# Hand-synchronised five-engine kernel for a three-layer compressed interaction network: symmetric-pair products, on-chip folding of the later layers' weights, split-precision matmuls

A Trainium2 kernel in raw Bass, reviewed for correctness before it was run.

## The reference

~~~python
import numpy as np
import jax
import jax.numpy as jnp
def _softmax(x, axis=-1):
    return jax.nn.softmax(x, axis=axis)
def _gelu(x):
    return jax.nn.gelu(x, approximate=True)
def _silu(x):
    return jax.nn.silu(x)
def _sigmoid(x):
    return jax.nn.sigmoid(x)
def _layernorm(x, axis=-1, eps=1e-05):
    m = jnp.mean(x, axis=axis, keepdims=True)
    v = jnp.var(x, axis=axis, keepdims=True)
    return (x - m) / jnp.sqrt(v + eps)
def _scatter_add(tgt, idx, src, axis=0):
    return tgt.at[idx].add(src)
def _segment_sum(src, seg, n):
    return jax.ops.segment_sum(src, seg, n)
kernel_name = 'mk_rec_standalone_d1_rec_r8_704400'
def setup_inputs(seed: int=0):
    np.random.seed(seed)
    _w = jnp.asarray
    def _rec_inputs():
        import jax
        import jax.numpy as jnp
        _rk = jax.random.key(seed)
        r_inputs = -0.00103678 + 1.00048 * jax.random.normal(jax.random.fold_in(_rk, 1), (512, 40, 16), jnp.float32)
        return r_inputs
    r_inputs = _rec_inputs()
    def _L0_rec_setup():
        import jax, jax.numpy as jnp
        import numpy as np
        B, M, D = (256, 40, 16)
        UNITS = [100, 100, 100]
        W_SCALE = 0.05
        key = jax.random.key(seed)
        ks = jax.random.split(key, 6)
        inputs = jax.random.normal(ks[0], (B, M, D), dtype=jnp.float32)
        W0 = jax.random.normal(ks[1], (M, M, UNITS[0]), dtype=jnp.float32) * W_SCALE
        W1 = jax.random.normal(ks[2], (M, UNITS[0], UNITS[1]), dtype=jnp.float32) * W_SCALE
        W2 = jax.random.normal(ks[3], (M, UNITS[1], UNITS[2]), dtype=jnp.float32) * W_SCALE
        b0 = jnp.zeros((UNITS[0],), dtype=jnp.float32)
        b1 = jnp.zeros((UNITS[1],), dtype=jnp.float32)
        b2 = jnp.zeros((UNITS[2],), dtype=jnp.float32)
        lin_w = jax.random.normal(ks[4], (sum(UNITS), 1), dtype=jnp.float32) * W_SCALE
        lin_b = jnp.zeros((1,), dtype=jnp.float32)
        return {'inputs': inputs, 'W0': W0, 'W1': W1, 'W2': W2, 'b0': b0, 'b1': b1, 'b2': b2, 'lin_w': lin_w, 'lin_b': lin_b}
    _L0_rec_all = _L0_rec_setup()
    _L0_rec_in = {k: v for k, v in _L0_rec_all.items() if k in ('W0', 'W1', 'W2', 'b0', 'b1', 'b2', 'lin_w', 'lin_b')}
    del _L0_rec_all
    return {'r_inputs': r_inputs, 'L0_rec_W0': _L0_rec_in['W0'], 'L0_rec_W1': _L0_rec_in['W1'], 'L0_rec_W2': _L0_rec_in['W2'], 'L0_rec_b0': _L0_rec_in['b0'], 'L0_rec_b1': _L0_rec_in['b1'], 'L0_rec_b2': _L0_rec_in['b2'], 'L0_rec_lin_w': _L0_rec_in['lin_w'], 'L0_rec_lin_b': _L0_rec_in['lin_b']}
def reference(r_inputs, L0_rec_W0, L0_rec_W1, L0_rec_W2, L0_rec_b0, L0_rec_b1, L0_rec_b2, L0_rec_lin_w, L0_rec_lin_b):
    import jax
    import jax.numpy as jnp
    def _L0_rec_ref(inputs, W0, W1, W2, b0, b1, b2, lin_w, lin_b):
        import jax, jax.numpy as jnp
        import numpy as np
        B, M, D = (256, 40, 16)
        UNITS = [100, 100, 100]
        W_SCALE = 0.05
        Ws = [W0, W1, W2]
        bs = [b0, b1, b2]
        base = inputs
        curr = base
        logit = []
        for Wk, bk in zip(Ws, bs):
            z = jnp.einsum('bid,bjd->bdij', base, curr)
            curr = jnp.einsum('bdij,ijh->bhd', z, Wk) + bk[None, :, None]
            logit.append(curr)
        pooled = jnp.sum(jnp.concatenate(logit, axis=1), axis=-1)
        out = pooled @ lin_w + lin_b
        return out
    y = _L0_rec_ref(r_inputs, L0_rec_W0, L0_rec_W1, L0_rec_W2, L0_rec_b0, L0_rec_b1, L0_rec_b2, L0_rec_lin_w, L0_rec_lin_b)
    return y
_drawn_inputs = setup_inputs
def setup_inputs(seed=0):
    import zlib
    import numpy as np
    out = dict(_drawn_inputs(seed))
    spreads = {'L0_rec_b0': (0.0, 0.1), 'L0_rec_b1': (0.0, 0.292), 'L0_rec_b2': (0.0, 0.294)}
    factors = {}
    for name, (base, spread) in spreads.items():
        noise = np.random.default_rng([zlib.crc32(name.encode()), seed]).standard_normal(out[name].shape)
        drawn = base * np.exp(spread * noise) if base else spread * noise
        out[name] = jnp.asarray(drawn.astype(out[name].dtype))
    for name, factor in factors.items():
        out[name] = (out[name] * factor).astype(out[name].dtype)
    return out
~~~

## The kernel

A first version; none has passed the check yet.

The kernel rewrites the network as a sum over k of c1[k]·q[k], where c1 and q are both quadratic forms in the inputs extended by a constant one. It uses the 861 unordered pairs in seven chunks of 123 rows. The weights of q are built on chip from W1, W2 and the linear head: the folded matrix goes to DRAM and is read back along diagonals to reach the pair layout. Each product is split into a rounded float32r part and a remainder, so three fast matmuls per half stand in for an fp32 one. DVE, ACT and PE run as a pipeline over 14 slots under manual semaphores.

~~~python
from contextlib import ExitStack
import concourse.bass as bass
from concourse import mybir
B, M, D = 512, 40, 16
H = 100
F = M + 1
J = H + 1
T = 3
C = (F // 2 + 1) // T
K = T * F
U = D // 2
N = 2 * B
NCH = U * C
SLOTS = 2 * C
LAG = 7
BODY = 2 * C
GI = 5
NG = M // GI + 1
DA, DB = 48, 64
WA, WB = F + 2, F + 3 * (C - 1)
def build(nc, xa, xw, w0_pairs, w1x, w2t, v_init, head, lin_b, out):
    fp32, f32r = mybir.dt.float32, mybir.dt.float32r
    ALU, ACT = mybir.AluOpType, mybir.ActivationFunctionType
    with ExitStack() as ctx:
        def sb(name, shape, dt=fp32):
            return ctx.enter_context(nc.sbuf_tensor(name, shape, dt))
        def sem(name):
            return ctx.enter_context(nc.semaphore(name))
        z_high = sb("z_high", [128, SLOTS, N], f32r)
        z_low = sb("z_low", [128, SLOTS, N], f32r)
        xb_z = sb("xb_z", [128, C, N])
        x_a = sb("x_a", [128, 2, N])
        wc_high = sb("wc_high", [128, C * J], f32r)
        wc_low = sb("wc_low", [128, C * J], f32r)
        wq_high = sb("wq_high", [128, C * J], f32r)
        wq_low = sb("wq_low", [128, C * J], f32r)
        pair_sb = sb("pair_sb", [128, 2, C * J])
        w2_d = sb("w2_d", [112, F * J])
        w1_post = sb("w1_post", [112, F * J])
        v_sb = sb("v_sb", [J, DB])
        head_sb = sb("head_sb", [H, 2])
        linb_sb = sb("linb_sb", [1, 1])
        const_sb = sb("const_sb", [1, 1])
        ones = sb("ones", [J, 1])
        acc = sb("acc", [J, N])
        out_sb = sb("out_sb", [1, B])
        c1_sb = [w1_post[0:J, i * N:(i + 1) * N] for i in range(2)]
        prod = w1_post[0:J, 2 * N:3 * N]
        c1_ps = [ctx.enter_context(nc.psum_tensor(f"c1_ps{i}", [128, N], fp32)) for i in range(2)]
        q_ps = [ctx.enter_context(nc.psum_tensor(f"q_ps{i}", [128, N], fp32)) for i in range(2)]
        v_ps = q_ps[1][0:H, B:B + M]
        const_ps = q_ps[1][0:1, 0:1]
        d_ps = [t[:, h * B:(h + 1) * B] for t in (c1_ps[1], q_ps[0]) for h in range(2)]
        out_ps = c1_ps[0][0:1, 0:B]
        d1 = nc.dram_tensor("d1", [DA, WB * J], fp32, kind="Internal")
        d2 = nc.dram_tensor("d2", [DB, WA * J], fp32, kind="Internal")
        xb_loaded = [sem(f"xb_loaded{c}") for c in range(C)]
        xa_loaded = [sem(f"xa_loaded{i}") for i in range(2)]
        w0_loaded, w1_loaded, w2_loaded = sem("w0_loaded"), sem("w1_loaded"), sem("w2_loaded")
        small_loaded = sem("small_loaded")
        d_stored = sem("d_stored")
        dpair_loaded = sem("dpair_loaded")
        out_stored = sem("out_stored")
        v_done, v_copied = sem("v_done"), sem("v_copied")
        dgroup_done, dgroup_copied = sem("dgroup_done"), sem("dgroup_copied")
        wsum_done, wc_ready, wq_ready = sem("wsum_done"), sem("wc_ready"), sem("wq_ready")
        whigh_done = sem("whigh_done")
        filled, t2_cleared = sem("filled"), sem("t2_cleared")
        z_done, high_done, low_done = sem("z_done"), sem("high_done"), sem("low_done")
        c1_done, c1_psum_free, c1_copied = sem("c1_done"), sem("c1_psum_free"), sem("c1_copied")
        q_chunks, q_psum_free = sem("q_chunks"), sem("q_psum_free")
        acc_done = sem("acc_done")
        total_done, out_ready = sem("total_done"), sem("out_ready")
        block = ctx.enter_context(nc.Block())
        def d_view(t, row, off, n, rows, row_step, inner, inner_step):
            return bass.AP(tensor=t, offset=off, ap=[[row_step, rows], [inner_step, n], [1, inner]])
        @block.sync
        def _(sp):
            def load_xa(u, par):
                sp.dma_start(x_a[:, par, :], xa[:, bass.ds(u * N, N)]).then_inc(xa_loaded[par], 16)
            def load_xb(u, c):
                sp.dma_start(xb_z[:, c, :], xw[3 * c:3 * c + 128, bass.ds(u * N, N)]).then_inc(xb_loaded[c], 16)
            load_xa(0, 0)
            load_xb(0, 0)
            sp.dma_start(w2_d[:, 0:M * H], w2t).then_inc(w2_loaded, 16)
            sp.dma_start(pair_sb[:, :, :], w0_pairs).then_inc(w0_loaded, 16)
            load_xb(0, 1)
            load_xb(0, 2)
            sp.dma_start(w1_post[:, :], w1x).then_inc(w1_loaded, 16)
            for c in range(3, C):
                load_xb(0, c)
            load_xa(1, 1)
            for c in range(C):
                sp.wait_ge(low_done, c + 1)
                load_xb(1, c)
            sp.wait_ge(wsum_done, 1)
            sp.wait_ge(t2_cleared, 1)
            sp.wait_ge(d_stored, 16 * 4)
            for t in range(T):
                for i0, n in ((0, 32), (32, F - 32)):
                    p = F * t + i0
                    ia = i0 - t + 2
                    sp.dma_start(pair_sb[p:p + n, 0, :].rearrange("p (c j) -> p c j", j=J),
                                 d_view(d1, 0, (ia * WB + i0) * J, C, n, (WB + 1) * J, J, T * J)
                                 ).then_inc(dpair_loaded, 16)
                    c0 = 1 if t == 0 else 0
                    sp.dma_start(pair_sb[p:p + n, 1, c0 * J:].rearrange("p (c j) -> p c j", j=J),
                                 d_view(d2, 0, ((i0 + 3 * c0 + 2) * WA + ia) * J, C - c0, n, (WA + 1) * J, J,
                                        T * WA * J)).then_inc(dpair_loaded, 16)
            with sp.Fori(0, U // 2 - 1) as it:
                for par in range(2):
                    u = it * 2 + (2 + par)
                    sp.wait_ge(z_done, (it * 2 + (1 + par)) * C)
                    load_xa(u, par)
                    for c in range(C):
                        sp.wait_ge(low_done, (it * 2 + (1 + par)) * C + (c + 1))
                        load_xb(u, c)
            sp.wait_ge(out_ready, 1)
            sp.dma_start(out, out_sb[:, :]).then_inc(out_stored, 16)
            sp.wait_ge(out_stored, 16)
        @block.vector
        def _(dve):
            def form(it, m):
                u, c = divmod(m, C)
                dve.wait_ge(xb_loaded[c], it * 32 + 16 * (u + 1))
                dve.wait_ge(xa_loaded[u % 2], it * 16 + 16 * (u // 2 + 1))
                nc.vector.tensor_tensor(xb_z[0:K, c, :], x_a[0:K, u % 2, :], xb_z[0:K, c, :],
                                        ALU.mult).then_inc(z_done, 1)
            def split(it, m):
                c = m % C
                dve.wait_ge(high_done, it * BODY + (m + 1))
                if m >= SLOTS - 1:
                    dve.wait_ge(q_chunks, it * BODY + (m + 1 - SLOTS))
                nc.vector.tensor_tensor(z_low[0:K, m % SLOTS, :], xb_z[0:K, c, :],
                                        z_high[0:K, m % SLOTS, :].bitcast(fp32), ALU.subtract).then_inc(low_done, 1)
            def product(it, u):
                dve.wait_ge(q_chunks, (it * 2 + (u + 1)) * C)
                dve.wait_ge(c1_copied, it * 2 + (u + 1))
                dve.wait_ge(acc_done, it * 2 + u)
                nc.vector.tensor_tensor(prod, q_ps[u % 2][0:J, :], c1_sb[u % 2], ALU.mult).then_inc(q_psum_free, 1)
                dve.wait_ge(q_psum_free, it * 2 + (u + 3))
                nc.vector.tensor_tensor(acc[:, :], acc[:, :], prod, ALU.add).then_inc(acc_done, 1)
            def steps(it, m0):
                for m in range(m0, m0 + BODY):
                    form(it, m)
                    if m > 0:
                        if m >= 20 and (m - 20) % C == 0:
                            product(it, (m - 20) // C)
                        split(it, m - 1)
            steps(0, 0)
            dve.wait_ge(filled, 1)
            with dve.Fori(0, NCH // BODY - 1) as it:
                steps(it, BODY)
            split(0, NCH - 1)
            product(0, U - 2)
            product(0, U - 1)
        @block.scalar
        def _(act):
            def round_high(it, m):
                act.wait_ge(z_done, it * BODY + (m + 1))
                if m >= SLOTS:
                    act.wait_ge(q_chunks, it * BODY + (m + 1 - SLOTS))
                nc.scalar.activation(z_high[0:K, m % SLOTS, :], xb_z[0:K, m % C, :], ACT.Copy).then_inc(high_done, 1)
            def copy_c1(it, u):
                act.wait_ge(c1_done, it * 2 + (u + 1))
                if u >= 1:
                    act.wait_ge(q_psum_free, it * 2 + (u + 1))
                nc.scalar.activation(c1_sb[u % 2], c1_ps[u % 2][0:J, :], ACT.Copy).then_inc(c1_copied, 1)
                act.wait_ge(c1_copied, it * 2 + (u + 1))
                act.sem_inc(c1_psum_free, 1)
            def copy_v():
                act.wait_ge(v_done, 1)
                act.wait_ge(small_loaded, 48)
                nc.scalar.activation(v_sb[0:H, 0:1], v_ps[:, M - 1:M], ACT.Copy)
                nc.scalar.activation(v_sb[0:H, 2:2 + M], v_ps, ACT.Copy)
                nc.scalar.activation(v_sb[0:H, F + 2:DB], v_ps[:, 0:DB - F - 2], ACT.Copy)
                nc.scalar.activation(const_sb[:, :], const_ps, ACT.Identity, bias=linb_sb[0:1, 0:1],
                                     scale=float(D)).then_inc(v_copied, 1)
            def copy_d(g):
                n = (GI if g < NG - 1 else 1) * J
                act.wait_ge(dgroup_done, g + 1)
                nc.scalar.activation(w2_d[0:DB, g * GI * J:g * GI * J + n], d_ps[g % 4][0:DB, 0:n],
                                     ACT.Copy).then_inc(dgroup_copied, 1)
            act.dma_start(v_sb[:, :], v_init).then_inc(small_loaded, 16)
            act.dma_start(head_sb[:, :], head).then_inc(small_loaded, 16)
            act.dma_start(linb_sb[:, :], lin_b).then_inc(small_loaded, 16)
            for m in range(BODY):
                if m == 4:
                    copy_v()
                if m == 7:
                    for g in range(NG):
                        copy_d(g)
                    act.wait_ge(dgroup_copied, NG)
                    act.sem_inc(c1_psum_free, 2)
                    act.sem_inc(q_psum_free, 2)
                    act.dma_start(d1[:, 0:F * J], w2_d[0:DA, :]).then_inc(d_stored, 16)
                    act.dma_start(d1[:, F * J:], w2_d[0:DA, 0:(WB - F) * J]).then_inc(d_stored, 16)
                    act.dma_start(d2[:, 2 * J:], w2_d[0:DB, :]).then_inc(d_stored, 16)
                    act.dma_start(d2[:, 0:2 * J], w2_d[0:DB, (F - 2) * J:]).then_inc(d_stored, 16)
                if m == 20 - LAG:
                    copy_c1(0, 0)
                round_high(0, m)
            with act.Fori(0, NCH // BODY - 1) as it:
                for m in range(BODY, 2 * BODY):
                    if (m - 20 + LAG) % C == 0:
                        copy_c1(it, (m - 20 + LAG) // C)
                    round_high(it, m)
            copy_c1(0, U - 1)
            act.wait_ge(total_done, 1)
            nc.scalar.activation(out_sb[:, :], out_ps, ACT.Identity, bias=const_sb[0:1, 0:1]).then_inc(out_ready, 1)
        @block.gpsimd
        def _(pool):
            nc.gpsimd.memset(ones[:, :], 1.0)
            nc.gpsimd.memset(acc[:, :], 0.0).then_inc(filled, 1)
            def weights(i, high, low, ready):
                a, b = pair_sb[0:K, 0, :], pair_sb[0:K, 1, :]
                nc.gpsimd.tensor_tensor(a, a, b, ALU.add).then_inc(wsum_done, 1)
                pool.wait_ge(wsum_done, 2 * i + 1)
                nc.gpsimd.tensor_copy(high[0:K, :], a).then_inc(whigh_done, 1)
                pool.wait_ge(whigh_done, i + 1)
                nc.gpsimd.tensor_tensor(low[0:K, :], a, high[0:K, :].bitcast(fp32), ALU.subtract).then_inc(ready, 1)
            pool.wait_ge(w0_loaded, 16)
            weights(0, wc_high, wc_low, wc_ready)
            pool.wait_ge(wc_ready, 1)
            nc.gpsimd.memset(pair_sb[0:F, 1, 0:J], 0.0).then_inc(t2_cleared, 1)
            nc.gpsimd.sem_inc(wsum_done, 1)
            pool.wait_ge(dpair_loaded, 16 * 4 * T)
            weights(1, wq_high, wq_low, wq_ready)
        @block.tensor
        def _(pe):
            def chunk_products(ps, high, low, m):
                c, slot = m % C, m % SLOTS
                for k, (w, z) in enumerate(((high, z_high), (low, z_high), (high, z_low))):
                    for h in range(2):
                        last = nc.tensor.matmul(ps[0:J, h * B:(h + 1) * B], w[0:K, c * J:(c + 1) * J],
                                                z[0:K, slot, h * B:(h + 1) * B],
                                                start=(c == 0 and k == 0), stop=(c == C - 1 and k == 2))
                return last
            def c1_chunk(it, m):
                u, c = divmod(m, C)
                pe.wait_ge(high_done, it * BODY + (m + 1))
                pe.wait_ge(low_done, it * BODY + (m + 1))
                if c == 0 and u >= 1:
                    pe.wait_ge(c1_psum_free, it * 2 + (u + 1))
                last = chunk_products(c1_ps[u % 2], wc_high, wc_low, m)
                if c == C - 1:
                    last.then_inc(c1_done, 1)
            def q_chunk(it, m):
                u, c = divmod(m, C)
                if c == 0:
                    pe.wait_ge(q_psum_free, it * 2 + (u + 1))
                chunk_products(q_ps[u % 2], wq_high, wq_low, m).then_inc(q_chunks, 1)
            pe.wait_ge(w2_loaded, 16)
            pe.wait_ge(small_loaded, 48)
            for k in range(M):
                nc.tensor.matmul(v_ps[:, k:k + 1], w2_d[0:H, k * H:(k + 1) * H], head_sb[:, 0:1],
                                 start=True, stop=True)
            nc.tensor.matmul(const_ps, head_sb[:, 0:1], head_sb[:, 1:2], start=True, stop=True).then_inc(v_done, 1)
            pe.wait_ge(wc_ready, 1)
            for m in range(LAG):
                c1_chunk(0, m)
                if m == 3:
                    pe.wait_ge(w1_loaded, 16)
                    pe.wait_ge(v_copied, 1)
                    for g in range(NG):
                        n = (GI if g < NG - 1 else 1) * J
                        if g >= 4:
                            pe.wait_ge(dgroup_copied, g - 3)
                        nc.tensor.matmul(d_ps[g % 4][0:DB, 0:n], v_sb[:, :], w1_post[0:J, g * GI * J:g * GI * J + n],
                                         start=True, stop=True).then_inc(dgroup_done, 1)
            pe.wait_ge(wq_ready, 1)
            whole = (NCH - LAG) // BODY
            with pe.Fori(0, whole) as it:
                for m in range(LAG, LAG + BODY):
                    c1_chunk(it, m)
                    q_chunk(it, m - LAG)
            for m in range(LAG + whole * BODY, NCH):
                c1_chunk(0, m)
                q_chunk(0, m - LAG)
            for m in range(NCH - LAG, NCH):
                q_chunk(0, m)
            pe.wait_ge(filled, 1)
            pe.wait_ge(acc_done, U)
            pe.wait_ge(c1_psum_free, U + 2)
            for h in range(2):
                last = nc.tensor.matmul(out_ps, ones[:, :], acc[:, h * B:(h + 1) * B], start=(h == 0), stop=(h == 1))
            last.then_inc(total_done, 1)
def kernel(r_inputs, L0_rec_W0, L0_rec_W1, L0_rec_W2, L0_rec_b0, L0_rec_b1, L0_rec_b2, L0_rec_lin_w, L0_rec_lin_b):
    import numpy as np
    import concourse.bacc as bacc
    from concourse.bass_utils import run_bass_kernel_spmd
    x, w0, w1, w2, b0, b1, b2, lw, lb = (np.asarray(a) for a in (
        r_inputs, L0_rec_W0, L0_rec_W1, L0_rec_W2, L0_rec_b0, L0_rec_b1, L0_rec_b2, L0_rec_lin_w, L0_rec_lin_b))
    f = x.dtype
    xt = np.ones((F, D * B), f)
    xt[:M] = x.transpose(1, 2, 0).reshape(M, D * B)
    p = np.arange(128)
    xa = np.ascontiguousarray(xt[(p % F - p // F) % F])
    xw = np.ascontiguousarray(xt[np.arange(128 + T * (C - 1)) % F])
    full = np.zeros((F, F, J), f)
    full[:M, :M, :H] = w0
    full[M, M, :H] = b0
    full[M, M, H] = 1
    rows = np.arange(K)
    a = (rows % F - rows // F) % F
    w0_pairs = np.zeros((128, 2, C, J), f)
    for c in range(C):
        b = (rows + T * c) % F
        w0_pairs[:K, 0, c] = full[a, b]
        w0_pairs[:K, 1, c] = full[b, a]
    w0_pairs[:F, 1, 0] = 0
    w1x = np.zeros((112, F, J), f)
    w1x[:H, :M, :H] = w1.transpose(2, 0, 1)
    w1x[:H, M, H] = b1
    w1x[H, M, :H] = lw[:H, 0]
    w2t = np.zeros((112, M, H), f)
    w2t[:H] = w2.transpose(2, 0, 1)
    v_init = np.zeros((J, DB), f)
    v_init[:H, [1, F + 1]] = lw[H:2 * H]
    v_init[H, [1, F + 1]] = 1
    arrays = {
        "xa": xa, "xw": xw, "w0_pairs": w0_pairs.reshape(128, 2, C * J), "w1x": w1x.reshape(112, F * J),
        "w2t": w2t.reshape(112, M * H), "v_init": v_init,
        "head": np.ascontiguousarray(np.stack([lw[2 * H:, 0], b2], 1)), "lin_b": lb.reshape(1, 1),
    }
    nc = bacc.Bacc("TRN2", target_bir_lowering=False, num_devices=1)
    args = [nc.dram_tensor(n, v.shape, mybir.dt.from_np(v.dtype), kind="ExternalInput").ap() for n, v in arrays.items()]
    out = nc.dram_tensor("out", (1, B), mybir.dt.float32, kind="ExternalOutput").ap()
    build(nc, *args, out)
    r = run_bass_kernel_spmd(nc, [arrays], core_ids=[0])
    return r.results[0]["out"].reshape(B, 1)
~~~

## The check

The check is the build for the chip, then a run in the instruction-level simulator with its race detector on. The run must end, and the outputs must be finite and agree with the reference within bounds. The ways it can end:

A. it passes
B. a data race: two accesses to the same memory (SBUF, PSUM or DRAM) that nothing orders, a PSUM bank conflict among them
C. a semaphore race: a wait that different increments can meet, or an increment or clear that is not ordered with a wait and can change what the wait sees
D. deadlock or hang: instructions wait on each other for ever, whether the build finds the cycle, the simulator stops, or the run times out
E. NaN or inf turns up in an output or on the way
F. wrong values: finite, but they differ from the reference by more than the check allows
G. a read of memory that was never written or still holds another tile's data, or an access out of bounds
H. the build refuses the kernel: no space, an operand or instruction that the hardware rules do not allow, or a check of the builder such as low-precision accumulation
I. the chip stops the program with an error

## The review, before the run

Constants: F=41, J=101, C=7, K=123, U=8, N=1024, NCH=56, SLOTS=BODY=14, NG=9.

**Pair algebra.** Row 41t+i of chunk c holds a=(i−t)%41 and b=(i+3c)%41. The offset 3c+t covers 0..20, so every unordered pair appears once. The diagonal is single: `w0_pairs[:F, 1, 0] = 0` on the host, and the `memset` of `pair_sb[0:F, 1, 0:J]` on chip. Column ia of `v_sb` means (ia−2)%41, and `copy_v` with `v_init` fills all 64. The reads of d1 reach row 42 of 48 and block 58 of 59. The reads of d2 reach row 60 of 64 and block 42 of 43. All biases, `lw` and `D·(b2·lw2)+lin_b` are accounted for.

**z slots.** `round_high` and `split` wait for q_chunks ≥ m−13 before reusing slot m%14. PE runs c1 of a chunk before q of it, so this covers both readers. In the loop, m=14 calls `split(it, 13)`, and `if m >= SLOTS - 1` supplies the wait that later trips need.

**xb_z and x_a.** `load_xb(u, c)` waits for low_done ≥ 7(u−1)+c+1. The split behind that count waited on high_done, so DVE and ACT have both finished reading. `load_xa` waits for z_done ≥ 7(u−1), the last form of unit u−2. The loop offsets it·32 and it·16 match the DMA increments.

**PSUM.** The four tensors fill eight banks. `d_ps` borrows c1_ps[1] and q_ps[0]. ACT adds 2 to both free semaphores only after `dgroup_copied` reaches NG. Unit u then waits for u+1, meaning that unit u−2 was read. Group g≥4 waits for g−3 copies. Each accumulation group owns one bank per half. The 40 single-column matmuls into one bank all start fresh and never accumulate; the Trainium skill's PSUM page says a start clears bits, not data.

**Aliases.** c1_sb and prod lie in `w1_post`. ACT writes there only after all dgroup_done; DVE's first write follows q_chunks, so it comes later still. `copy_d` overwrites `w2_d` after the V matmuls. The d stores follow `act.wait_ge(dgroup_copied, NG)`, and SP waits for d_stored 64. SP also waits for t2_cleared, which follows wc_ready, so the diagonal loads cannot overtake Pool's reads of pair_sb.

**Same-engine hazards.** prod is read after q_psum_free ≥ u+3, exactly 2+(u+1). acc and prod reuse wait on acc_done. const_sb reaches its last reader through v_copied, PE and dgroup_done.

**Shared semaphores.** q_psum_free is raised by ACT and DVE, but ACT's +2 precedes PE's first q chunk and hence the first product. wsum_done goes 1, 2, 3, all from Pool, and 3 is the value waited for.

**Deadlock.** ACT stops at m=7 for the D groups. PE needs only chunks 0–3 before them, and DVE can supply seven without PE's D matmuls. SP's blocking before its loop needs nothing from chunk 14. In steady state product(u−2) sits at DVE step 7u+6, while its dependent `copy_c1(u)` is at ACT step 7u+13. At product(0), q_chunks ≥ 7 needs c1(13), whose split came at step 14. Totals close: 56 c1 and 56 q chunks, 8 copies, 8 products, dpair_loaded 12·16=192, and c1_psum_free 10 at the end.

**Space and initialisation.** SBUF is about 208,070 bytes per partition against the roughly 208 KiB (212,992) that the Trainium skill's SBUF page gives, so it fits with about 4.9 KB to spare. All reads stay within 0:K, 0:J or 0:H rows that were written. DVE's input pairs all start at partition 0, and products take one PSUM input.

**Numerics.** Only the low·low term is dropped; accumulation is fp32.

**Least trust.** The float32r operands deserve the least trust: 101 stationary columns at odd offsets, and Pool writing float32r. The builder could have a rule there that no page states. The next doubt is the number of loop-dependent wait values per engine.

A 0.66, B 0.09, C 0.04, D 0.04, E 0.01, F 0.04, G 0.02, H 0.09, I 0.01
Forecast: A

## The result

The version passed the check.

## Why

No earlier try and no run with a part left out is shown. The pass settles the outcome; the reasons below come from reading the code.

**z slots.** From m=14 on, `round_high` writes slot m%14 only after `act.wait_ge(q_chunks, it * BODY + (m + 1 - SLOTS))`, which means q chunk m−14 is finished. PE runs c1 of a chunk before its q, and `.then_inc(q_chunks, 1)` sits on the last matmul of the q chunk, so every PE reader of the slot is done; DVE's read of it in `split` came earlier, because c1 waits on `low_done`. A threshold one lower would let ACT overwrite `z_high` while that q chunk still reads it. `split` waits on `high_done` for the same chunk, so it inherits this order; its own `q_chunks` wait repeats it.

**xb_z and x_a.** `form` writes in place, ACT rounds from the result, and DVE subtracts. `load_xb` waits on `low_done`, the last of the three. Waiting on `z_done` there would have let the DMA overwrite data that ACT and DVE still read. `x_a` has `form` as its only reader, so `z_done` is enough for it: unit u waits for 7(u−1), the end of unit u−2.

**PSUM handover.** `d_ps` borrows `c1_ps[1]` and `q_ps[0]`. ACT runs `act.wait_ge(dgroup_copied, NG)` before `act.sem_inc(c1_psum_free, 2)` and `act.sem_inc(q_psum_free, 2)`. In `copy_c1`, the line `act.wait_ge(c1_copied, it * 2 + (u + 1))` likewise stands before `act.sem_inc(c1_psum_free, 1)`. These waits matter: the Trainium skill's page "PSUM — Partial Sum Buffer" says that a semaphore step taken by the sequencer does not show that earlier engine work has completed. Without them the free counts would not by themselves show that ACT has finished reading the bank.

**The preamble.** On PE, the D matmuls come after c1 chunk 3 and before `pe.wait_ge(wq_ready, 1)`. On ACT, `copy_d` comes at m=7, after chunks 0 to 6 are rounded, so DVE can bring `low_done` to 7 and SP can leave its unit-1 loads. The chain then runs from the D copies through `d_stored`, `dpair_loaded` and Pool to `wq_ready`, and does not return to itself. Had the D matmuls stood after c1 chunk 7 on PE, there would be a cycle: PE at chunk 7 would wait for `c1_psum_free` ≥ 2 and for ACT's rounding of chunk 7. Both lie on ACT behind `copy_d`, which would wait for PE's later D matmuls. That variant was not run.

**Folded weights.** `v_sb` holds 64 columns, and the second store into each of `d1` and `d2` repeats column blocks, so diagonal reads with row step `WB + 1` or `WA + 1` never need to wrap. For t=0, `c0 = 1` leaves the cleared diagonal alone. With `c0 = 0`, squared terms would count twice: finite but wrong.

**Counts.** `dpair_loaded` reaches 12·16 = 192, the value Pool waits for. `acc_done` ends at 8 and `c1_psum_free` at 10, which the final PE waits require. The declared SBUF tensors come to about 208,070 bytes per partition, and the build accepted them.

**Not settled.** The pass shows that the float32r operands and the Pool writes of them are accepted here, not how wide the error margin is. It also does not show which waits are redundant, or whether the race detector would accept the kernel without them.

## On a chip

No run on a chip is shown, so whether float32r rounding in ACT's and Pool's copies and in PE matches the simulator closely enough for the high and low split is open. The ordering argument rests on the code's semaphores; the numerical behaviour on silicon and the speed rest on nothing shown.

## The review in hindsight

The forecast was right. The deciding step was to give each reused buffer its last reader and a threshold: q_chunks ≥ m−13 for the slots, low_done for `xb_z`, z_done for `x_a`, and the +2 handover for the borrowed banks. Following the preamble across ACT, PE, SP and Pool then closed the deadlock question with numbers.

One argument is looser than it reads. The review says that `if m >= SLOTS - 1` "supplies the wait that later trips need". On those trips `split` already waits on `high_done` for the same chunk, and ACT raised it only after the same `q_chunks` threshold. The order would hold without that wait; the wait that carries it is the one in `round_high`, which the review also names.

The review also passed over the wait placed just before ACT's `sem_inc` in `copy_c1`, which makes the free count mean that the copy is complete. The doubt about float32r was stated as a doubt with no rule behind it, and the build and run accepted the operands.

## What to carry to other kernels

In a hand-synchronised pipeline, find the last reader of each reused buffer and check that the refill waits on that reader's count, with the threshold worked out for the first trip and a later one. Where a semaphore is raised by a separate sequencer instruction such as `sem_inc` rather than by the producing one, look for a completion wait or an explicit drain before it. For scratch PSUM borrowed during setup, check that the free count is raised only after the last copy out, and that the setup work precedes, on every engine, the first instruction that needs that count.
